# A change to a kernel

A Trainium2 kernel in raw Bass. Each change is traced through the code before it is run; then its result is given, and at the end why.

## The inputs

The reference program's inputs, by name, type and shape:

~~~text
x: float32 [2, 512, 128]
ctx_1024: float32 [2, 154, 128]
mask_BxSxS2_bk0: bool [2, 512, 154]
L0_xattn_Wq: float32 [128, 128]
L0_xattn_bq: float32 [128]
L0_xattn_Wk: float32 [128, 128]
L0_xattn_bk: float32 [128]
L0_xattn_Wv: float32 [128, 128]
L0_xattn_bv: float32 [128]
L0_xattn_Wo: float32 [128, 128]
L0_xattn_bo: float32 [128]
L0_ffn_gate_w: float32 [8, 128]
L0_ffn_ln_w: float32 [128]
L0_ffn_ln_b: float32 [128]
L0_ffn_fc1s: float32 [8, 512, 128]
L0_ffn_b1s: float32 [8, 512]
L0_ffn_fc2s: float32 [8, 128, 512]
L0_ffn_b2s: float32 [8, 128]
L1_xattn_W_attn: float32 [128, 256]
L1_ffn_Wr: float32 [128, 32]
L1_ffn_br: float32 [32]
L1_ffn_Wg_s: float32 [128, 64]
L1_ffn_bg_s: float32 [64]
L1_ffn_Wu_s: float32 [128, 64]
L1_ffn_bu_s: float32 [64]
L1_ffn_Wd_s: float32 [64, 128]
L1_ffn_bd_s: float32 [128]
L1_ffn_Wg: float32 [32, 128, 64]
L1_ffn_bg: float32 [32, 64]
L1_ffn_Wu: float32 [32, 128, 64]
L1_ffn_bu: float32 [32, 64]
L1_ffn_Wd: float32 [32, 64, 128]
L1_ffn_bd: float32 [32, 128]
~~~

## The kernel

This version passes the check below. Parts that the changes do not touch are left out, as marked.

~~~python
from contextlib import ExitStack
import numpy as np
import concourse.bass as bass
from concourse import mybir
P = 128
D = 128
B, S = 2, 512
T = B * S // P
TB = T // B
SK = 154
HEADS, DH = 16, 8
HH = HEADS // 2
FLAT = HH * SK
NBLK = -(-FLAT // P)
HW = HH * DH
COMBOS = 2 * B
E0, F0 = 8, 512
FT = F0 // P
CAP = B * S // E0
E1, I1, TOP = 32, 64, 8
PAIRS = E1 // 2 + 1
LOOPS = PAIRS // 3
GW = 3 * P + P
REC = GW + 2
EPS = 1e-5
ROUGH_AT = (1, 3, 6, 7)
SECOND_PICKS = {0: (0, 2), 1: (2, 5), 2: (5, T)}
VGROUPS = ((0, 4), (4, 8), (8, NBLK))
SHIFTS = [28, 24, 20, 16, 12, 8, 4, 0]
MASKED = -3.0e38
NOSLOT = 200.0
# ... lines 32 to 36 left out
ALU = mybir.AluOpType
ACT = mybir.ActivationFunctionType
AX = mybir.AxisListType
PACK = {}
# ... lines 41 to 46 left out
NPACK = _at
def build(nc, x_d, ctx2_d, ctxk_d, mask_d, watt_d, ind_d, pack_d, rows_d, gate_d, fc1_d, fc2_d, wout_d, wr_d, rec_d,
          bd_d, out_d):
    with ExitStack() as ctx:
        def sb(name, shape, dt=F32):
            return ctx.enter_context(nc.sbuf_tensor(name, shape, dt))
        def sem(name):
            return ctx.enter_context(nc.semaphore(name))
# ... lines 55 to 67 left out
        bank = ctx.enter_context(nc.psum_tensor("bank", [P, 8, 512], F32))
# ... lines 69 to 75 left out
        watt = sb("watt", [P, 6, D])
# ... lines 77 to 83 left out
        def const(name):
            return pack[:, PACK[name][0]:PACK[name][1]]
# ... lines 86 to 89 left out
        qa, qb, ka, kb = lay(arena_a, ([P, 2, S], [P, 2, S], [P, 2, NBLK * P], [P, 2, NBLK * P]))
# ... lines 91 to 97 left out
        vraw, vaug, pT = lay(arena_c, ([P, NBLK, D], [P, B, 2, NBLK, P], [P, 3, S]))
        ind = pT[HW:HW + HH, :, :].rearrange("p a b -> p (a b)")[:, 0:NBLK * P]
        ygT, hid, aff, ex, left, wsel, wT, wrow, slotT, sm = lay(arena_c, (
            [P, E0 * P], [P, 2, FT, P], [P, T, E1], [P, T, E1], [P, T, E1], [P, T, E1], [E1, T * P],
            [2 * E0, E0 * P], [E0, T * P // 2], [P, T, SK]))
# ... lines 103 to 118 left out
        xn = sb("xn", [P, T, D])
# ... lines 120 to 122 left out
        khi, klo = lay(arena_e, ([P, 2, B, SK], [P, 2, B, SK]))
        ohi, olo = lay(arena_e, ([P, E0, D], [P, E0, D]))
        smax = sb("smax", [P, COMBOS * TB, HH])
        osb = sb("osb", [P, S])
        att = sb("att", [P, S])
        attT = sb("attT", [P, S])
        x1 = sb("x1", [P, T, D])
# ... lines 130 to 159 left out
        bias = sb("bias", [P, 3, 2])
        def f32(ap):
            return ap.bitcast(F32)
        L = {n: sem("ld_" + n) for n in ("x0", "x1", "ctx2", "watt", "pack", "rows", "gate", "fc1", "fc2", "ctxa",
                                          "ctxb", "mask", "wout", "wr", "bd", "ind")}
        names = """var_ready rstd_ready consts_ready xn_ready xnT_psum xnT_ready q_psum qhi_ready qlo_ready k_psum
        kT_ready khi_ready klo_ready ka_first kb_ind expanded v_psum vraw_ready vaug_ready rough_done max_done
        mT_psum mT_ready score_psum exp_done pv_done o_psum osb_ready rsum_done att_ready attT_ready proj_psum xbo_ready
        pad_zero x1_ready y0_ready y0T_psum y0T_ready logit_psum lgsub_ready lgexp_ready sc_ready screp_ready srep_psum srep_ready
        count_ready ok_ready nok_psum delta_ready prefix_ready cand_ready thr_psum gteq_ready pre_psum slot_ready
        pick_ready yh_ready yhi_ready ylo_ready res_ready gath_psum ygT_ready wrow_psum wrow_ready w_psum w_ready
        esel_ready slotT_psum slotT_ready slotb_psum fc1_psum hid_ready schi_ready sclo_ready
        fc2_psum ohi_ready olo_ready pickT_ready scat_psum scT_ready back_psum x2_ready
        y2_ready y2T_psum y2T_ready s1_psum keep_ready sm_ready negmax_ready p1_ready p1n_ready p1T_psum p1T_ready
        co_psum co_ready o1_psum x3_ready y3_ready y3T_psum y3T_ready y3hi_ready y3lo_ready
        lr_psum aff0_ready ex_ready wsel_ready wT_psum wT_ready w3_ready w3ones_ready bdhi_ready bdlo_ready rec_ready0 rec_ready1 rec_ready2 split_ready
        bias_ready rec_asked split_begun gate_psum upw_psum sil_ready gu_ready hh_ready hhi_ready hlo_ready down_done y_psum yT_ready
        warm_done outT_psum out_ready stored dve_chain""".split()
        Z = {n: sem(n) for n in names}
        block = ctx.enter_context(nc.Block())
        @block.sync
        def _(sp):
            sp.dma_start(x[:, 0:TB], x_d[:, 0:TB]).then_inc(L["x0"], 16)
            sp.dma_start(watt[:, :, :], watt_d).then_inc(L["watt"], 16)
            sp.dma_start(x[:, TB:], x_d[:, TB:]).then_inc(L["x1"], 16)
            sp.dma_start(rows[:, :], rows_d).then_inc(L["rows"], 16)
            sp.dma_start(gate[:, :], gate_d).then_inc(L["gate"], 16)
            sp.dma_start(fc1[:, :, :], fc1_d).then_inc(L["fc1"], 16)
            sp.dma_start(fc2[:, :, :, :], fc2_d).then_inc(L["fc2"], 16)
            sp.dma_start(mask[:, :, :], mask_d).then_inc(L["mask"], 16)
            sp.dma_start(ctxa[:, :, :], ctxk_d[0:P]).then_inc(L["ctxa"], 16)
            sp.dma_start(ctxb[:, :, :], ctxk_d[P:SK]).then_inc(L["ctxb"], 16)
            sp.dma_start(wout[:, :, :], wout_d).then_inc(L["wout"], 16)
            sp.dma_start(wr[:, :], wr_d).then_inc(L["wr"], 16)
            sp.dma_start(bd[:, :], bd_d).then_inc(L["bd"], 16)
            for n in range(3):
                sp.dma_start(rec[:, n, :], rec_d[n]).then_inc(Z["rec_ready%d" % n], 16)
            with sp.Fori(1, LOOPS) as m:
                for u in range(3):
                    sp.wait_ge(Z["split_ready"], m * 3 + (u - 2))
                    sp.sem_inc(Z["rec_asked"], 1)
                    sp.dma_start(rec[:, u, :], rec_d[bass.ds(m * 3 + u, 1)].rearrange("o p c -> (o p) c"))\
                        .then_inc(Z["rec_ready%d" % u], 16)
            for n in range(3 * LOOPS, PAIRS):
                sp.wait_ge(Z["split_ready"], n - 2)
                sp.dma_start(rec[:, n % 3, :], rec_d[n]).then_inc(Z["rec_ready%d" % (n % 3)], 16)
            for b in range(B):
                sp.wait_ge(Z["out_ready"], b + 1)
                sp.dma_start(out_d[:, b * TB:(b + 1) * TB], out[:, b * TB:(b + 1) * TB]).then_inc(Z["stored"], 16)
            sp.wait_ge(Z["stored"], 16 * B)
        @block.gpsimd
        def _(pool):
            rstds = [0]
            def rsqrt():
                rstds[0] += 1
                pool.wait_ge(Z["var_ready"], rstds[0])
                h = (rstds[0] - 1) % 2
                pool.tensor_tensor(rstd[:, h], vareps[:, h], neghalf[:, :], ALU.pow).then_inc(Z["rstd_ready"], 1)
# ... lines 218 to 220 left out
            pool.memset(ka[:, :, FLAT:].bitcast(F32), 0.0).then_inc(Z["pad_zero"], 1)
            pool.memset(kb[:, :, FLAT:].bitcast(F32), 0.0).then_inc(Z["pad_zero"], 1)
            pool.wait_ge(Z["consts_ready"], 3)
            rsqrt()
            pool.wait_ge(Z["rstd_ready"], 1)
            pool.wait_ge(Z["pad_zero"], 2)
            expansions = [0]
            def expand(dst, src, c, rows):
                b, g = c // 2, c % 2
                expansions[0] += 1
                if expansions[0] > 1:
                    pool.wait_ge(Z["expanded"], expansions[0] - 1)
                pool.tensor_tensor(dst[0:rows, c % 2, 0:FLAT].rearrange("p (h k) -> p h k", h=HH),
                                   f32(src[0:rows, g, b, None, :]).broadcast_to([rows, HH, SK]),
                                   const("headmask")[0:rows, :, None].broadcast_to([rows, HH, SK]),
                                   ALU.mult).then_inc(Z["expanded"], 1)
            def values(b):
                pool.wait_ge(Z["vraw_ready"], 3 * (b + 1))
                for g in range(2):
                    v = vaug[:, b, g, :, :].rearrange("p i (a h d) -> p i a h d", a=2, h=HH)
                    pool.tensor_tensor(v[:, :, g], vraw[:, :, g * HW:(g + 1) * HW].rearrange("p i (h d) -> p i h d", h=HH),
                                       vm[:, :, :, None].broadcast_to([P, NBLK, HH, DH]), ALU.mult)\
                        .then_inc(Z["vaug_ready"], 1)
            vm = const("vmask").rearrange("p (i h) -> p i h", i=NBLK)
            pool.wait_ge(Z["klo_ready"], 1)
            expand(kb, klo, 0, HW)
            pool.wait_ge(Z["expanded"], 1)
            for b in range(B):
                for g in range(2):
                    v = vaug[:, b, g, :, :].rearrange("p i (a h d) -> p i a h d", a=2, h=HH)
                    pool.tensor_copy(v[:, :, 1 - g], vm[:, :, :, None].broadcast_to([P, NBLK, HH, DH]))\
                        .then_inc(Z["pad_zero"], 1)
                if b == 0:
                    values(0)
                    expand(ka, khi, 1, P)
                    expand(kb, klo, 1, HW)
                    rsqrt()
            for c in range(2, COMBOS):
                if c == 2:
                    pool.wait_ge(L["x0"], 16)
                    pool.wait_ge(L["x1"], 16)
                    pool.tensor_tensor(x1[:, :, :], x[:, :, :], const("bo")[:, None, :].broadcast_to([P, T, D]),
                                       ALU.add).then_inc(Z["xbo_ready"], 1)
                pool.wait_ge(Z["o_psum"], c - 1)
                expand(ka, khi, c, P)
# ... lines 266 to 269 left out
            rsqrt()
            rsqrt()
            rsqrt()
            rsqrt()
            pool.wait_ge(Z["y0_ready"], 2 * TB)
            pool.tensor_tensor(res[:, :, :], x1[:, :, :], y0[:, :, :], ALU.add).then_inc(Z["res_ready"], 1)
            pool.memset(sm[:, :, :], MASKED).then_inc(Z["pad_zero"], 1)
            pool.wait_ge(Z["yhi_ready"], 1)
            pool.tensor_tensor(ylo[:, :, :], xn[:, :, :], f32(yhi[:, :, :]), ALU.subtract).then_inc(Z["ylo_ready"], 1)
            pool.wait_ge(Z["schi_ready"], 1)
            pool.tensor_tensor(schl[:, :, E0:], sc[:, :, :], f32(schl[:, :, 0:E0]), ALU.subtract)\
                .then_inc(Z["sclo_ready"], 1)
            pool.wait_ge(Z["gath_psum"], 2)
# ... lines 283 to 291 left out
            def split(u):
                pool.tensor_copy(whi[:, u, :], rec[:, u, 0:GW])\
                    .then_inc(Z["bias_ready"], 1)
                pool.tensor_copy(bias[:, u, :], rec[:, u, GW:REC]).then_inc(Z["bias_ready"], 1)
            def split_lo(u):
                pool.tensor_tensor(wlo[:, u, :], rec[:, u, 0:3 * P], f32(whi[:, u, 0:3 * P]), ALU.subtract)\
                    .then_inc(Z["split_ready"], 1)
# ... lines 299 to 320 left out
        def _(dve):
            chain = [0]
            def link(ins):
                chain[0] += 1
                ins.then_inc(Z["dve_chain"], 1)
                dve.wait_ge(Z["dve_chain"], chain[0])
            norms = [0]
            def measure(src, t0):
                h = norms[0] % 2
                norms[0] += 1
                for i in range(TB):
                    ins = dve.bn_stats(stats[:, h, i, :], src[:, t0 + i, :])
                link(ins)
                for i in range(TB):
                    ins = dve.bn_aggr(mv[:, h, i, :], stats[:, h, i, :])
                link(ins)
                dve.tensor_scalar_add(vareps[:, h], mv[:, h, :, 1], EPS).then_inc(Z["var_ready"], 1)
                return norms[0]
            def center(n, src, dst, t0, done):
                h = (n - 1) % 2
                dve.wait_ge(Z["rstd_ready"], n)
                for i in range(TB):
                    dve.tensor_scalar(dst[:, t0 + i, :], src[:, t0 + i, :], mv[:, h, i, 0:1], rstd[:, h, i:i + 1],
                                      ALU.subtract, ALU.mult).then_inc(Z[done], 1)
            def norm(src, dst, t0, done):
                center(measure(src, t0), src, dst, t0, done)
# ... lines 347 to 349 left out
            dve.wait_ge(Z["kT_ready"], 2)
            dve.tensor_copy(khi[:, :, :, :], kT[:, :, :, :]).then_inc(Z["khi_ready"], 1)
            dve.wait_ge(Z["khi_ready"], 1)
            dve.tensor_tensor(klo[:, :, :, :], kT[:, :, :, :], f32(khi[:, :, :, :]), ALU.subtract)\
# ... lines 354 to 358 left out
            def q_lo(c):
                dve.wait_ge(Z["qhi_ready"], 2 * c + 2)
                dve.scalar_tensor_tensor(qa[HW:P, c % 2, :], bank[HW:P, 6, :], const("bq")[HW:P, c % 2:c % 2 + 1],
                                         f32(qa[HW:P, c % 2, :]), ALU.add, ALU.subtract)\
                    .then_inc(Z["qlo_ready"], 1)
            def maxima(c, i):
                n = c * TB + i
                c0 = 3 * 512 * (i % 2) if c == 0 else 0
                dve.wait_ge(Z["rough_done"], n + 1)
                dve.tensor_reduce(smax[:, n, :], flat[:, c0:c0 + FLAT].rearrange("p (h k) -> p h k", h=HH), AX.X, ALU.max)\
                    .then_inc(Z["max_done"], 1)
            def normalise(c):
                g = c % 2
                own, other = slice(g * HW, (g + 1) * HW), slice((1 - g) * HW, (2 - g) * HW)
                dve.wait_ge(Z["osb_ready"], c + 1)
                if c >= 2:
                    dve.wait_ge(Z["attT_ready"], 1)
                dve.reciprocal(att[own, :], osb[other, :]).then_inc(Z["rsum_done"], 1)
                dve.wait_ge(Z["rsum_done"], c + 1)
                dve.tensor_tensor(att[own, :], osb[own, :], att[own, :], ALU.mult).then_inc(Z["att_ready"], 1)
            def residual(b):
                dve.wait_ge(Z["proj_psum"], b + 1)
                dve.wait_ge(Z["xbo_ready"], 1)
                v = x1[:, b * TB:(b + 1) * TB, :].rearrange("p t d -> p (t d)")
                dve.tensor_tensor(v, bank[:, 7, :], v, ALU.add).then_inc(Z["x1_ready"], 1)
            q_lo(0)
            for i in range(TB):
                maxima(0, i)
            dve.wait_ge(L["x1"], 16)
            norm(x, xn, TB, "xn_ready")
            dve.tensor_copy(trib[:, :], const("tri")).then_inc(Z["consts_ready"], 1)
            dve.tensor_copy(groupb[:, :], const("group")).then_inc(Z["consts_ready"], 1)
            def logit_bank(b):
                return bank[:, (2, 6)[b], 0:TB * E0].rearrange("p (t e) -> p t e", t=TB)
            def gate_shift(b):
                ts = slice(b * TB, (b + 1) * TB)
                dve.wait_ge(Z["logit_psum"], b + 1)
                link(dve.tensor_reduce(small[:, 0, ts], logit_bank(b), AX.X, ALU.max))
                dve.tensor_tensor(lg[:, ts], logit_bank(b), small[:, 0, ts, None].broadcast_to([P, TB, E0]), ALU.subtract)\
                    .then_inc(Z["lgsub_ready"], 1)
            def gate_scores(b):
                ts = slice(b * TB, (b + 1) * TB)
                dve.wait_ge(Z["lgexp_ready"], b + 1)
                link(dve.tensor_reduce(small[:, 1, ts], lg[:, ts], AX.X, ALU.add))
                link(dve.reciprocal(small[:, 2, ts], small[:, 1, ts]))
                dve.tensor_tensor(sc[:, ts], lg[:, ts], small[:, 2, ts, None].broadcast_to([P, TB, E0]), ALU.mult)\
                    .then_inc(Z["sc_ready"], 1)
                dve.wait_ge(Z["sc_ready"], b + 1)
                dve.tensor_copy(screp[:, ts], sc[:, ts, :, None].broadcast_to([P, TB, E0, P // E0]))\
                    .then_inc(Z["screp_ready"], 1)
            for c in range(COMBOS):
                if c + 1 < COMBOS:
                    q_lo(c + 1)
                    for i in range(TB):
                        if c and i == 1:
                            normalise(c - 1)
                        maxima(c + 1, i)
                    if c == 2:
                        residual(0)
            normalise(2)
            dve.wait_ge(Z["x1_ready"], 1)
            norm(x1, y0, 0, "y0_ready")
            dve.wait_ge(Z["y0_ready"], TB)
            norm(y0, xn, 0, "yh_ready")
            gate_shift(0)
            dve.wait_ge(L["mask"], 16)
            dve.tensor_scalar(keep[:, :, :], mask[:, :, :], 0.0, None, ALU.is_equal).then_inc(Z["keep_ready"], 1)
            gate_scores(0)
            normalise(COMBOS - 1)
            residual(1)
            dve.wait_ge(Z["x1_ready"], 2)
            norm(x1, y0, TB, "y0_ready")
            dve.wait_ge(Z["y0_ready"], T)
            n = measure(y0, TB)
            gate_shift(1)
            center(n, y0, xn, TB, "yh_ready")
            gate_scores(1)
            dve.memset(prefix[:, :], 0).then_inc(Z["prefix_ready"], 1)
            dve.wait_ge(Z["prefix_ready"], 1)
            dve.wait_ge(Z["srep_ready"], 2)
            for k, shift in enumerate(SHIFTS):
                c = const("cand0") if k == 0 else cand[:, :].bitcast(F32)
                if k:
# ... lines 442 to 451 left out
                else:
                    dve.tensor_scalar(delta[:, 0:1], nok, -1.0, None, ALU.add).then_inc(Z["delta_ready"], 1)
                dve.tensor_scalar(delta[:, 1:2], nok, -1.0, float(1 << shift), ALU.add, ALU.mult)\
                    .then_inc(Z["delta_ready"], 1)
# ... lines 456 to 479 left out
            def picks(g, t):
                n = E0 // 2
                for e in range(g * n, (g + 1) * n):
                    ins = dve.tensor_scalar(pick[:, t, e, :], const("iota"), slot[:, t, e:e + 1], None, ALU.is_equal)
                ins.then_inc(Z["pick_ready"], 1)
            def picks_turned(e):
                for b in range(B):
                    if b and e >= 2:
                        low_out(e - 2)
                    dve.wait_ge(Z["slotb_psum"], 2 * e + b + 1)
                    dve.tensor_scalar(pickT[:, e, b * S:(b + 1) * S], bank[:, 5, :], const("row"), None, ALU.is_equal)\
                        .then_inc(Z["pickT_ready"], 1)
            def slot_scores(g):
                dve.wait_ge(Z["w_psum"], g + 1)
                n = E0 // 2
                dve.tensor_copy(wslot[:, g * n:(g + 1) * n], bank[:, 1, 0:n]).then_inc(Z["w_ready"], 1)
            def low_out(e):
                dve.wait_ge(Z["ohi_ready"], e + 1)
                dve.scalar_tensor_tensor(olo[:, e, :], bank[:, 4, 0:D], wslot[:, e:e + 1], f32(ohi[:, e, :]),
                                         ALU.mult, ALU.subtract).then_inc(Z["olo_ready"], 1)
            for t in range(T):
                picks(0, t)
# ... lines 502 to 512 left out
            for b in range(B):
                dve.wait_ge(Z["back_psum"], b + 1)
                dve.tensor_tensor(half(x2, b), bank[:, b, :], half(res, b), ALU.add).then_inc(Z["x2_ready"], 1)
                dve.wait_ge(Z["x2_ready"], b + 1)
                n.append(measure(x2, b * TB))
            for b in range(B):
                center(n[b], x2, xn, b * TB, "y2_ready")
            dve.wait_ge(Z["keep_ready"], 1)
            dve.wait_ge(Z["pad_zero"], 2)
            for b in range(B):
                t0 = b * TB
                dve.wait_ge(Z["s1_psum"], b + 1)
                dve.copy_predicated(sm[:, t0:t0 + 3, :], keep[:, t0:t0 + 3, :],
                                    bank[:, 2 + 2 * b, 0:3 * SK].rearrange("p (t k) -> p t k", t=3))
                link(dve.copy_predicated(sm[:, t0 + 3, :], keep[:, t0 + 3, :], bank[:, 3 + 2 * b, 0:SK]))
# ... lines 528 to 539 left out
            for b in range(B):
                dve.wait_ge(Z["o1_psum"], b + 1)
                dve.tensor_tensor(half(x3, b), bank[:, 2 + 2 * b, :], half(x2, b), ALU.add).then_inc(Z["x3_ready"], 1)
                dve.wait_ge(Z["x3_ready"], b + 1)
                n.append(measure(x3, b * TB))
# ... lines 545 to 576 left out
            def hidden(k, c, u, first=False):
                dve.wait_ge(Z["sil_ready"], k + 1)
                dve.wait_ge(Z["upw_psum"], k + 1)
                dve.scalar_tensor_tensor(gu[:, c, :], bank[:, 2 + c, :], bias[:, u, 1:2], sil[:, c, :],
                                         ALU.add, ALU.mult).then_inc(Z["gu_ready"], 1)
                if not first:
                    low_hidden(k - 1, 1 - c)
                dve.wait_ge(Z["gu_ready"], k + 1)
                dve.tensor_tensor(hh[:, c, :], gu[:, c, :], bank[:, 4 + c, :], ALU.mult).then_inc(Z["hh_ready"], 1)
            def low_hidden(k, c):
                dve.wait_ge(Z["hhi_ready"], k + 1)
                dve.tensor_tensor(hlo[:, c, :], hh[:, c, :], f32(hhi[:, c, :]), ALU.subtract)\
                    .then_inc(Z["hlo_ready"], 1)
# ... lines 590 to 604 left out
        def _(act):
# ... lines 606 to 609 left out
            for g in range(2):
                act.wait_ge(Z["k_psum"], g + 1)
                act.activation(kT[:, g, :, :].rearrange("p b k -> p (b k)"), bank[:, 3 + g, 0:B * SK], ACT.Identity,
                               bias=const("bk")[:, g:g + 1]).then_inc(Z["kT_ready"], 1)
            def turned(b):
                act.wait_ge(Z["xnT_psum"], b + 1)
                act.copy(xnT[:, b * S:(b + 1) * S], bank[:, 6, :]).then_inc(Z["xnT_ready"], 1)
            def queries(c):
                act.wait_ge(Z["q_psum"], c + 1)
                bq = const("bq")[:, c % 2:c % 2 + 1]
                act.activation(qa[:, c % 2, :], bank[:, 6, :], ACT.Identity, bias=bq).then_inc(Z["qhi_ready"], 1)
                act.activation(qb[0:HW, c % 2, :], bank[0:HW, 6, :], ACT.Identity, bias=bq[0:HW])\
                    .then_inc(Z["qhi_ready"], 1)
            def values(b, r):
                if b and r == 0:
                    act.wait_ge(Z["vaug_ready"], 2 * b)
                i0, i1 = VGROUPS[r]
                act.wait_ge(Z["v_psum"], 3 * b + r + 1)
                act.copy(vraw[:, i0:i1, :].rearrange("p i d -> p (i d)"), bank[:, 6, 0:(i1 - i0) * P])\
                    .then_inc(Z["vraw_ready"], 1)
            def minus_max(c):
                act.wait_ge(Z["mT_psum"], c + 1)
                act.mul(qb[HW:HW + HH, c % 2, :], bank[0:HH, 7, :], -1.0).then_inc(Z["mT_ready"], 1)
            def with_bias(b):
                act.wait_ge(Z["att_ready"], 2 * (b + 1))
                act.activation(attT[:, :], att[:, :], ACT.Identity, bias=const("bv")).then_inc(Z["attT_ready"], 1)
            def outputs(c):
                act.wait_ge(Z["o_psum"], c + 1)
                if c:
                    act.wait_ge(Z["att_ready"], c)
                act.copy(osb[:, :], bank[:, 5, :]).then_inc(Z["osb_ready"], 1)
            def gate_input(b):
                act.wait_ge(Z["y0T_psum"], b + 1)
                act.copy(xnT[:, b * S:(b + 1) * S], bank[:, b, :]).then_inc(Z["y0T_ready"], 1)
            def gate_exp(b):
                act.wait_ge(Z["lgsub_ready"], b + 1)
                v = lg[:, b * TB:(b + 1) * TB, :]
                act.activation(v, v, ACT.Exp).then_inc(Z["lgexp_ready"], 1)
            def gate_rows(b):
                act.wait_ge(Z["srep_psum"], b + 1)
                act.copy(srep[:, b * S:(b + 1) * S], bank[:, 3 + b, :]).then_inc(Z["srep_ready"], 1)
            turned(0)
            queries(0)
            act.wait_ge(L["ind"], 16)
            act.wait_ge(Z["pad_zero"], 2)
            for n in range(2):
                act.copy(kb[HW:HW + HH, n, :], ind).then_inc(Z["kb_ind"], 1)
            for r in range(3):
                values(0, r)
            minus_max(0)
            for c in range(COMBOS):
                for i in range(NBLK):
                    n = c * NBLK + i
                    act.wait_ge(Z["score_psum"], n + 1)
                    if n >= 3:
                        act.wait_ge(*((Z["o_psum"], (n - 2) // NBLK) if (n - 2) % NBLK == 0 else
                                      (Z["pv_done"], n - 2 - (n - 3) // NBLK)))
                    elif n == 0:
# ... lines 668 to 670 left out
                    if c and i == 0:
                        outputs(c - 1)
                    if c + 1 < COMBOS and i == 0:
                        queries(c + 1)
                    if c == 3 and i == 7:
                        gate_input(0)
                    if c == 0 and i == 4:
                        turned(1)
                    if c == 1 and i in (2, 4, 6):
                        values(1, i // 2 - 1)
                    if c == 2 and i == 5:
                        with_bias(0)
                    if c + 1 < COMBOS and i == 8:
                        minus_max(c + 1)
            gate_exp(0)
            outputs(COMBOS - 1)
            gate_rows(0)
            with_bias(1)
            gate_input(1)
            gate_exp(1)
            gate_rows(1)
            act.wait_ge(Z["yh_ready"], T)
            act.copy(yhi[:, :, :], xn[:, :, :]).then_inc(Z["yhi_ready"], 1)
            act.wait_ge(Z["sc_ready"], 2)
            act.copy(schl[:, :, 0:E0], sc[:, :, :]).then_inc(Z["schi_ready"], 1)
            act.copy(esel[:, :].rearrange("p (e j) -> p e j", e=E0), ident[0:E0, 0:E0, None].broadcast_to([E0, E0, P]))\
                .then_inc(Z["esel_ready"], 1)
            act.activation(warm[:, :], neghalf[:, 0:1], ACT.Gelu_apprx_tanh).then_inc(Z["warm_done"], 1)
            for b in range(B):
                act.wait_ge(Z["slotT_psum"], b + 1)
                act.copy(slotT[:, b * S:(b + 1) * S], bank[0:E0, 6 + b, :]).then_inc(Z["slotT_ready"], 1)
            def gathered(g):
                cs = slice(g * S, (g + 1) * S)
                act.wait_ge(Z["gath_psum"], g + 1)
                act.activation(ygT[:, cs], bank[:, 0, :], ACT.Identity, bias=const("ln_b"), scale=const("ln_w"))\
                    .then_inc(Z["ygT_ready"], 1)
                act.wait_ge(Z["wrow_psum"], g + 1)
                act.copy(wrow[:, cs], bank[0:2 * E0, 1, :]).then_inc(Z["wrow_ready"], 1)
            def high_out(e):
                act.wait_ge(Z["fc2_psum"], e + 1)
                act.wait_ge(Z["w_ready"], 1 + 2 * e // E0)
                act.activation(ohi[:, e, :], bank[:, 4, 0:D], ACT.Copy, scale=wslot[:, e:e + 1])\
                    .then_inc(Z["ohi_ready"], 1)
# ... lines 714 to 750 left out
            def silu(k, c, u):
                act.wait_ge(Z["gate_psum"], k + 1)
                act.activation(sil[:, c, :], bank[:, c, :], ACT.Silu, bias=bias[:, u, 0:1]).then_inc(Z["sil_ready"], 1)
            def high_hidden(k, c, free=True):
                act.wait_ge(Z["hh_ready"], k + 1)
                if free:
                    act.wait_ge(Z["down_done"], k - 1)
                act.copy(hhi[:, c, :], hh[:, c, :]).then_inc(Z["hhi_ready"], 1)
            def act_step(k, c, u, free=True):
                act.wait_ge(Z["hh_ready"], k - 1)
                silu(k, c, u)
                high_hidden(k - 1, 1 - c, free)
# ... lines 763 to 782 left out
        def _(pe):
            def turn(dst, src, n=P):
                return pe.transpose(dst, src, ident[0:n, 0:n])
            free6 = [None]
            def take6(sem_, count):
                if free6[0]:
                    pe.wait_ge(*free6[0])
                free6[0] = (sem_, count)
# ... lines 791 to 796 left out
            def turned(b):
                take6(Z["xnT_ready"], b + 1)
                pe.wait_ge(Z["xn_ready"], TB * (b + 1))
                for i in range(TB):
                    ins = turn(bank[:, 6, i * P:(i + 1) * P], xn[:, b * TB + i, :])
                ins.then_inc(Z["xnT_psum"], 1)
            def queries(c):
                b, g = c // 2, c % 2
                take6(Z["qlo_ready"], c + 1)
                pe.wait_ge(Z["xnT_ready"], b + 1)
                pe.matmul(bank[:, 6, :], watt[:, g, :], xnT[:, b * S:(b + 1) * S], start=True, stop=True)\
                    .then_inc(Z["q_psum"], 1)
            def values(b, r):
                take6(Z["vraw_ready"], 3 * b + r + 1)
                i0, i1 = VGROUPS[r]
                for i in range(i0, i1):
                    o = (P * i) % SK
                    ins = pe.matmul(bank[:, 6, (i - i0) * D:(i - i0 + 1) * D], ctx2[:, b, o:o + P], watt[:, 4, :],
                                    start=True, stop=True)
                ins.then_inc(Z["v_psum"], 1)
            chunks = ((0, 512), (512, 1024), (1024, FLAT))
            def rough(c, i):
                n = c * TB + i
                c0 = 0
                if c:
                    pe.wait_ge(Z["max_done"], n)
                else:
                    c0 = 3 * 512 * (i % 2)
                    if i >= 2:
                        pe.wait_ge(Z["max_done"], i - 1)
                if i == 0:
                    pe.wait_ge(Z["qlo_ready"], c + 1)
                    if c:
                        pe.wait_ge(Z["expanded"], 2 * c)
                    else:
                        pe.wait_ge(Z["ka_first"], 1)
                for k0, k1 in chunks:
                    ins = pe.matmul(flat[:, c0 + k0:c0 + k1], qa[:, c % 2, i * P:(i + 1) * P], ka[:, c % 2, k0:k1],
                                    start=True, stop=True)
                ins.then_inc(Z["rough_done"], 1)
            def maxima(c):
                pe.wait_ge(Z["max_done"], TB * (c + 1))
                if c:
                    pe.wait_ge(Z["mT_ready"], c)
                if c == 3:
                    pe.wait_ge(Z["x1_ready"], 1)
                for i in range(TB):
                    ins = turn(bank[0:HH, 7, i * P:(i + 1) * P], smax[:, c * TB + i, :])
                ins.then_inc(Z["mT_psum"], 1)
            def scores(c, i):
# ... lines 847 to 849 left out
                if i == 0:
                    pe.wait_ge(Z["qhi_ready"], 2 * c + 2)
                    pe.wait_ge(Z["mT_ready"], c + 1)
                    pe.wait_ge(Z["expanded"], 2 * c + 1)
                    if c == 0:
                        pe.wait_ge(Z["kb_ind"], 2)
                        pe.wait_ge(Z["pad_zero"], 2)
                cols = slice(i * P, (i + 1) * P)
                pe.matmul(bank[:, 3 + n % 2, :], ka[:, c % 2, cols], qa[:, c % 2, :], start=True, stop=False)
                pe.matmul(bank[:, 3 + n % 2, :], kb[0:HW + HH, c % 2, cols], qb[0:HW + HH, c % 2, :],
                          start=False, stop=True).then_inc(Z["score_psum"], 1)
            def attend(c, i):
                b, g, n = c // 2, c % 2, c * NBLK + i
                if i == 0:
                    pe.wait_ge(Z["vaug_ready"], 2 * (b + 1))
                    pe.wait_ge(Z["pad_zero"], 2 + 2 * (b + 1))
                    if c:
                        pe.wait_ge(Z["osb_ready"], c)
                pe.wait_ge(Z["exp_done"], n + 1)
                ins = pe.matmul(bank[:, 5, :], vaug[:, b, g, i, :], pT[:, n % 3, :], start=(i == 0),
                                stop=(i == NBLK - 1))
                ins.then_inc(Z["o_psum"] if i == NBLK - 1 else Z["pv_done"], 1)
            def project(b):
                pe.wait_ge(Z["attT_ready"], b + 1)
                pe.wait_ge(Z["mT_ready"], 3 if b == 0 else 4)
                for i in range(TB):
                    ins = pe.matmul(bank[:, 7, i * P:(i + 1) * P], attT[:, i * P:(i + 1) * P], watt[:, 5, :],
                                    start=True, stop=True)
                ins.then_inc(Z["proj_psum"], 1)
            def gate_turn(b):
                pe.wait_ge(Z["y0_ready"], TB * (b + 1))
                for i in range(TB):
                    ins = turn(bank[:, b, i * P:(i + 1) * P], y0[:, b * TB + i, :])
                ins.then_inc(Z["y0T_psum"], 1)
            def logits(b):
                pe.wait_ge(L["gate"], 16)
                pe.wait_ge(Z["y0T_ready"], b + 1)
                for i in range(TB):
                    t = b * TB + i
                    ins = pe.matmul(bank[:, (2, 6)[b], i * E0:(i + 1) * E0], xnT[:, t * P:(t + 1) * P], gate[:, :],
                                    start=True, stop=True)
                ins.then_inc(Z["logit_psum"], 1)
            def score_rows(b):
                pe.wait_ge(Z["screp_ready"], b + 1)
                for i in range(TB):
                    ins = turn(bank[:, 3 + b, i * P:(i + 1) * P], screp[:, b * TB + i].rearrange("p e j -> p (e j)"))
                ins.then_inc(Z["srep_psum"], 1)
            turned(0)
            queries(0)
# ... lines 899 to 904 left out
            for c in range(COMBOS):
                for i in range(NBLK):
                    if c * NBLK + i + 1 < COMBOS * NBLK:
                        scores(c + (i + 1) // NBLK, (i + 1) % NBLK)
                    if c + 1 < COMBOS:
                        if i == 0:
                            queries(c + 1)
                        if i in ROUGH_AT:
                            rough(c + 1, ROUGH_AT.index(i))
                    if c == 0 and i == 4:
                        turned(1)
                    if c == 1 and i in (2, 4, 6):
                        values(1, i // 2 - 1)
                    if c == 2 and i == 7:
                        project(0)
                    if c == 3 and i == 6:
# ... lines 921 to 926 left out
            score_rows(0)
            project(1)
            gate_turn(1)
            logits(1)
            score_rows(1)
            pe.wait_ge(Z["consts_ready"], 5)
            pe.wait_ge(Z["x1_ready"], 2)
            for k in range(len(SHIFTS)):
                pe.wait_ge(Z["ok_ready"], k + 1)
                if k:
                    pe.wait_ge(Z["delta_ready"], 2 * k)
                pe.matmul(bank[:, 7, 0:1], groupb[:, :], okb[:, :], start=True, stop=True).then_inc(Z["nok_psum"], 1)
            pe.wait_ge(Z["prefix_ready"], len(SHIFTS) + 1)
            turn(bank[:, 6, 0:P], prefix[:, :].bitcast(F32).broadcast_to([P, P])).then_inc(Z["thr_psum"], 1)
            pe.wait_ge(Z["gteq_ready"], 2)
            pv = bank[:, 6, 0:2 * T * E0].rearrange("p (k t e) -> p k t e", k=2, t=T)
# ... lines 943 to 977 left out
            def slot_scores(g):
                n = E0 // 2
                pe.wait_ge(Z["wrow_ready"], g + 1)
                for j in range(n):
                    e = g * n + j
                    ins = pe.matmul(bank[:, 1, j:j + 1], wrow[:, e * P:(e + 1) * P],
                                    const("esel")[0:2 * E0, e:e + 1], start=True, stop=True)
                ins.then_inc(Z["w_psum"], 1)
            def slots_of(e, b):
                pe.wait_ge(Z["slotT_ready"], b + 1)
                pe.wait_ge(Z["esel_ready"], 1)
                if e or b:
                    pe.wait_ge(Z["pickT_ready"], 2 * e + b)
                pe.matmul(bank[:, 5, :], esel[:, e * P:(e + 1) * P], slotT[:, b * S:(b + 1) * S],
                          start=True, stop=True).then_inc(Z["slotb_psum"], 1)
            def first_layer(e):
                pe.wait_ge(Z["ygT_ready"], 1 + 2 * e // E0)
                if e >= 2:
                    pe.wait_ge(Z["hid_ready"], FT * (e - 1))
                for f in range(FT):
                    ins = pe.matmul(bank[:, 2 + e % 2, f * P:(f + 1) * P], fc1[:, e, f * P:(f + 1) * P],
                                    ygT[:, e * P:(e + 1) * P], start=True, stop=True)
                ins.then_inc(Z["fc1_psum"], 1)
            def second_layer(e):
                pe.wait_ge(Z["hid_ready"], FT * (e + 1))
                if e:
                    pe.wait_ge(Z["olo_ready"], e)
                pe.matmul(bank[:, 4, 0:D], onesrow[:, :], rows[0:1, e * D:(e + 1) * D], start=True, stop=False)
                for f in range(FT):
                    ins = pe.matmul(bank[:, 4, 0:D], hid[:, e % 2, f, :], fc2[:, e, f, :], start=False,
                                    stop=(f == FT - 1))
                ins.then_inc(Z["fc2_psum"], 1)
            def scatter(e):
                pe.wait_ge(Z["olo_ready"], e + 1)
                pe.wait_ge(Z["pickT_ready"], 2 * (e + 1))
                for b in range(B):
                    cs = slice(b * S, (b + 1) * S)
                    pe.matmul(bank[:, 6 + b, :], ohi[:, e, :], pickT[:, e, cs], start=(e == 0), stop=False)
                    ins = pe.matmul(bank[:, 6 + b, :], olo[:, e, :], pickT[:, e, cs], start=False, stop=(e == E0 - 1))
                    if e == E0 - 1:
                        ins.then_inc(Z["scat_psum"], 1)
# ... lines 1019 to 1082 left out
            def gate_and_up(c, u):
                cs = slice(c * S, (c + 1) * S)
                for j in range(2):
                    w = slice(j * P, (j + 1) * P)
                    d = bank[:, 2 * j + c, :]
                    pe.matmul(d, whi[:, u, w], y3hi[:, cs], start=True, stop=False)
                    pe.matmul(d, whi[:, u, w], y3lo[:, cs], start=False, stop=False)
                    ins = pe.matmul(d, wlo[:, u, w], y3hi[:, cs], start=False, stop=True)
                    if j == 0:
                        ins.then_inc(Z["gate_psum"], 1)
            def router_weights(c, u):
                pe.matmul(bank[:, 4 + c, :], whi[0:3 * E1, u, 3 * P:GW], w3[:, c * S:(c + 1) * S],
                          start=True, stop=True).then_inc(Z["upw_psum"], 1)
# ... lines 1096 to 1113 left out
            def down(k, c, u, last=False):
                pe.wait_ge(Z["hhi_ready"], k + 1)
                w = slice(2 * P, 3 * P)
                d = bank[:, 6 + c, :]
                pe.matmul(d, whi[:, u, w], hhi[:, c, :], start=False, stop=False, skip_group_check=True)
                pe.matmul(d, wlo[:, u, w], hhi[:, c, :], start=False, stop=False, skip_group_check=True)
                pe.wait_ge(Z["hlo_ready"], k + 1)
                ins = pe.matmul(d, whi[:, u, w], hlo[:, c, :], start=False, stop=last, skip_group_check=True)
                ins.then_inc(Z["y_psum"] if last else Z["down_done"], 1)
# ... lines 1123 to 1172 left out
def kernel(**inputs):
# ... lines 1174 to 1221 left out
    args = [nc.dram_tensor(k, v.shape, mybir.dt.from_np(v.dtype), kind="ExternalInput").ap()
            for k, v in arrays.items()]
    out = nc.dram_tensor("out_0", (P, T, D), F32, kind="ExternalOutput").ap()
# ... lines 1225 to 1228 left out
~~~

## The check

Each version is built for the chip and then run in the instruction-level simulator with its race detector on. The run must end, and the outputs must be finite and agree with the reference within bounds. A version can fail by a data race, a semaphore race, a deadlock, NaN or inf, wrong values, a read of memory that it has not written, or a refusal by the build. The simulator fills memory that was never written with NaN and refuses most reads of bytes that still belong to an earlier tile.

## Change 1, to the kernel above

~~~diff
--- before.py
+++ after.py
@@ -165,7 +165,7 @@
         names = """var_ready rstd_ready consts_ready xn_ready xnT_psum xnT_ready q_psum qhi_ready qlo_ready k_psum
         kT_ready khi_ready klo_ready ka_first kb_ind expanded v_psum vraw_ready vaug_ready rough_done max_done
         mT_psum mT_ready score_psum exp_done pv_done o_psum osb_ready rsum_done att_ready attT_ready proj_psum xbo_ready
-        pad_zero x1_ready y0_ready y0T_psum y0T_ready logit_psum lgsub_ready lgexp_ready sc_ready screp_ready srep_psum srep_ready
+        pad_zero ones_ready sm_filled x1_ready y0_ready y0T_psum y0T_ready logit_psum lgsub_ready lgexp_ready sc_ready screp_ready srep_psum srep_ready
         count_ready ok_ready nok_psum delta_ready prefix_ready cand_ready thr_psum gteq_ready pre_psum slot_ready
         pick_ready yh_ready yhi_ready ylo_ready res_ready gath_psum ygT_ready wrow_psum wrow_ready w_psum w_ready
         esel_ready slotT_psum slotT_ready slotb_psum fc1_psum hid_ready schi_ready sclo_ready
@@ -177,6 +177,10 @@
         warm_done outT_psum out_ready stored dve_chain""".split()
         Z = {n: sem(n) for n in names}
         block = ctx.enter_context(nc.Block())
+        def indicators(copy, b, g):
+            v = vaug[:, b, g, :, :].rearrange("p i (a h d) -> p i a h d", a=2, h=HH)
+            mask_ = const("vmask").rearrange("p (i h) -> p i h", i=NBLK)
+            copy(v[:, :, 1 - g], mask_[:, :, :, None].broadcast_to([P, NBLK, HH, DH])).then_inc(Z["ones_ready"], 1)
         @block.sync
         def _(sp):
             sp.dma_start(x[:, 0:TB], x_d[:, 0:TB]).then_inc(L["x0"], 16)
@@ -244,17 +248,13 @@
             vm = const("vmask").rearrange("p (i h) -> p i h", i=NBLK)
             pool.wait_ge(Z["klo_ready"], 1)
             expand(kb, klo, 0, HW)
-            pool.wait_ge(Z["expanded"], 1)
-            for b in range(B):
-                for g in range(2):
-                    v = vaug[:, b, g, :, :].rearrange("p i (a h d) -> p i a h d", a=2, h=HH)
-                    pool.tensor_copy(v[:, :, 1 - g], vm[:, :, :, None].broadcast_to([P, NBLK, HH, DH]))\
-                        .then_inc(Z["pad_zero"], 1)
-                if b == 0:
-                    values(0)
-                    expand(ka, khi, 1, P)
-                    expand(kb, klo, 1, HW)
-                    rsqrt()
+            expand(ka, khi, 1, P)
+            expand(kb, klo, 1, HW)
+            pool.wait_ge(Z["expanded"], 3)
+            values(0)
+            for g in range(2):
+                indicators(pool.tensor_copy, 1, g)
+            rsqrt()
             for c in range(2, COMBOS):
                 if c == 2:
                     pool.wait_ge(L["x0"], 16)
@@ -273,7 +273,7 @@
             rsqrt()
             pool.wait_ge(Z["y0_ready"], 2 * TB)
             pool.tensor_tensor(res[:, :, :], x1[:, :, :], y0[:, :, :], ALU.add).then_inc(Z["res_ready"], 1)
-            pool.memset(sm[:, :, :], MASKED).then_inc(Z["pad_zero"], 1)
+            pool.memset(sm[:, :, :], MASKED).then_inc(Z["sm_filled"], 1)
             pool.wait_ge(Z["yhi_ready"], 1)
             pool.tensor_tensor(ylo[:, :, :], xn[:, :, :], f32(yhi[:, :, :]), ALU.subtract).then_inc(Z["ylo_ready"], 1)
             pool.wait_ge(Z["schi_ready"], 1)
@@ -367,25 +367,24 @@
                 dve.wait_ge(Z["rough_done"], n + 1)
                 dve.tensor_reduce(smax[:, n, :], flat[:, c0:c0 + FLAT].rearrange("p (h k) -> p h k", h=HH), AX.X, ALU.max)\
                     .then_inc(Z["max_done"], 1)
-            def normalise(c):
+            def normalise(c, c0=0, c1=S):
                 g = c % 2
                 own, other = slice(g * HW, (g + 1) * HW), slice((1 - g) * HW, (2 - g) * HW)
                 dve.wait_ge(Z["osb_ready"], c + 1)
                 if c >= 2:
                     dve.wait_ge(Z["attT_ready"], 1)
-                dve.reciprocal(att[own, :], osb[other, :]).then_inc(Z["rsum_done"], 1)
-                dve.wait_ge(Z["rsum_done"], c + 1)
-                dve.tensor_tensor(att[own, :], osb[own, :], att[own, :], ALU.mult).then_inc(Z["att_ready"], 1)
-            def residual(b):
-                dve.wait_ge(Z["proj_psum"], b + 1)
+                dve.reciprocal(att[own, c0:c1], osb[other, c0:c1]).then_inc(Z["rsum_done"], 1)
+                dve.wait_ge(Z["rsum_done"], c + 1 + (c0 > 0))
+                dve.tensor_tensor(att[own, c0:c1], osb[own, c0:c1], att[own, c0:c1], ALU.mult)\
+                    .then_inc(Z["att_ready"], 1)
+            def residual(b, c0=0, c1=S):
+                dve.wait_ge(Z["proj_psum"], b + 1 + (c0 > 0))
                 dve.wait_ge(Z["xbo_ready"], 1)
-                v = x1[:, b * TB:(b + 1) * TB, :].rearrange("p t d -> p (t d)")
-                dve.tensor_tensor(v, bank[:, 7, :], v, ALU.add).then_inc(Z["x1_ready"], 1)
+                v = x1[:, b * TB:(b + 1) * TB, :].rearrange("p t d -> p (t d)")[:, c0:c1]
+                dve.tensor_tensor(v, bank[:, 7, c0:c1], v, ALU.add).then_inc(Z["x1_ready"], 1)
             q_lo(0)
             for i in range(TB):
                 maxima(0, i)
-            dve.wait_ge(L["x1"], 16)
-            norm(x, xn, TB, "xn_ready")
             dve.tensor_copy(trib[:, :], const("tri")).then_inc(Z["consts_ready"], 1)
             dve.tensor_copy(groupb[:, :], const("group")).then_inc(Z["consts_ready"], 1)
             def logit_bank(b):
@@ -413,6 +412,9 @@
                         if c and i == 1:
                             normalise(c - 1)
                         maxima(c + 1, i)
+                        if c == 0 and i == 1:
+                            dve.wait_ge(L["x1"], 16)
+                            norm(x, xn, TB, "xn_ready")
                     if c == 2:
                         residual(0)
             normalise(2)
@@ -424,15 +426,17 @@
             dve.wait_ge(L["mask"], 16)
             dve.tensor_scalar(keep[:, :, :], mask[:, :, :], 0.0, None, ALU.is_equal).then_inc(Z["keep_ready"], 1)
             gate_scores(0)
-            normalise(COMBOS - 1)
-            residual(1)
-            dve.wait_ge(Z["x1_ready"], 2)
+            for c0, c1 in ((0, S // 2), (S // 2, S)):
+                normalise(COMBOS - 1, c0, c1)
+            for c0, c1 in ((0, S // 2), (S // 2, S)):
+                residual(1, c0, c1)
+            dve.wait_ge(Z["x1_ready"], 3)
             norm(x1, y0, TB, "y0_ready")
             dve.wait_ge(Z["y0_ready"], T)
             n = measure(y0, TB)
             gate_shift(1)
+            gate_scores(1)
             center(n, y0, xn, TB, "yh_ready")
-            gate_scores(1)
             dve.memset(prefix[:, :], 0).then_inc(Z["prefix_ready"], 1)
             dve.wait_ge(Z["prefix_ready"], 1)
             dve.wait_ge(Z["srep_ready"], 2)
@@ -518,7 +522,7 @@
             for b in range(B):
                 center(n[b], x2, xn, b * TB, "y2_ready")
             dve.wait_ge(Z["keep_ready"], 1)
-            dve.wait_ge(Z["pad_zero"], 2)
+            dve.wait_ge(Z["sm_filled"], 1)
             for b in range(B):
                 t0 = b * TB
                 dve.wait_ge(Z["s1_psum"], b + 1)
@@ -630,9 +634,10 @@
             def minus_max(c):
                 act.wait_ge(Z["mT_psum"], c + 1)
                 act.mul(qb[HW:HW + HH, c % 2, :], bank[0:HH, 7, :], -1.0).then_inc(Z["mT_ready"], 1)
-            def with_bias(b):
-                act.wait_ge(Z["att_ready"], 2 * (b + 1))
-                act.activation(attT[:, :], att[:, :], ACT.Identity, bias=const("bv")).then_inc(Z["attT_ready"], 1)
+            def with_bias(b, c0=0, c1=S):
+                act.wait_ge(Z["att_ready"], 2 * (b + 1) + (c0 > 0))
+                act.activation(attT[:, c0:c1], att[:, c0:c1], ACT.Identity, bias=const("bv"))\
+                    .then_inc(Z["attT_ready"], 1)
             def outputs(c):
                 act.wait_ge(Z["o_psum"], c + 1)
                 if c:
@@ -654,6 +659,8 @@
             act.wait_ge(Z["pad_zero"], 2)
             for n in range(2):
                 act.copy(kb[HW:HW + HH, n, :], ind).then_inc(Z["kb_ind"], 1)
+            for g in range(2):
+                indicators(act.copy, 0, g)
             for r in range(3):
                 values(0, r)
             minus_max(0)
@@ -685,7 +692,8 @@
             gate_exp(0)
             outputs(COMBOS - 1)
             gate_rows(0)
-            with_bias(1)
+            for c0, c1 in ((0, S // 2), (S // 2, S)):
+                with_bias(1, c0, c1)
             gate_input(1)
             gate_exp(1)
             gate_rows(1)
@@ -862,7 +870,7 @@
                 b, g, n = c // 2, c % 2, c * NBLK + i
                 if i == 0:
                     pe.wait_ge(Z["vaug_ready"], 2 * (b + 1))
-                    pe.wait_ge(Z["pad_zero"], 2 + 2 * (b + 1))
+                    pe.wait_ge(Z["ones_ready"], 2 * (b + 1))
                     if c:
                         pe.wait_ge(Z["osb_ready"], c)
                 pe.wait_ge(Z["exp_done"], n + 1)
@@ -870,12 +878,14 @@
                                 stop=(i == NBLK - 1))
                 ins.then_inc(Z["o_psum"] if i == NBLK - 1 else Z["pv_done"], 1)
             def project(b):
-                pe.wait_ge(Z["attT_ready"], b + 1)
-                pe.wait_ge(Z["mT_ready"], 3 if b == 0 else 4)
-                for i in range(TB):
+                pe.wait_ge(Z["mT_ready"], 3 + b)
+                for i in range(TB):
+                    half = b and i >= TB // 2
+                    pe.wait_ge(Z["attT_ready"], b + 1 + half)
                     ins = pe.matmul(bank[:, 7, i * P:(i + 1) * P], attT[:, i * P:(i + 1) * P], watt[:, 5, :],
                                     start=True, stop=True)
-                ins.then_inc(Z["proj_psum"], 1)
+                    if i == TB - 1 or (b and i == TB // 2 - 1):
+                        ins.then_inc(Z["proj_psum"], 1)
             def gate_turn(b):
                 pe.wait_ge(Z["y0_ready"], TB * (b + 1))
                 for i in range(TB):
@@ -930,7 +940,7 @@
             logits(1)
             score_rows(1)
             pe.wait_ge(Z["consts_ready"], 5)
-            pe.wait_ge(Z["x1_ready"], 2)
+            pe.wait_ge(Z["x1_ready"], 3)
             for k in range(len(SHIFTS)):
                 pe.wait_ge(Z["ok_ready"], k + 1)
                 if k:
~~~

### Trace

1. The hunks in order.
 - Names: `ones_ready` and `sm_filled` added.
 - New helper `indicators(copy, b, g)` writes the constant half of `vaug` and increments `ones_ready`.
 - Pool prologue: expansions 2 and 3 move ahead of `values(0)`; pool keeps `indicators` for b=1 only; `rsqrt()` follows.
 - `sm` memset now increments `sm_filled`.
 - DVE `normalise` and `residual` take a column range; the waits on `rsum_done` and `proj_psum` gain `(c0 > 0)`.
 - The second `norm(x, ...)` moves into the combo loop, after `maxima(1, 1)`.
 - The last combo runs in two halves; `x1_ready` reaches 3.
 - `gate_scores(1)` moves ahead of `center`.
 - The wait before `copy_predicated` becomes `sm_filled`.
 - ACT: `with_bias` in halves; `indicators(act.copy, 0, g)`.
 - PE: `attend` waits on `ones_ready`; `project` waits per i and, for b=1, increments `proj_psum` twice; the wait on `x1_ready` becomes 3.

2. `ones_ready` has two producers. Can the pool's two increments meet the PE's wait for 2 before ACT has written b=0? ACT issues `indicators(act.copy, 0, g)` and then `values(0, r)`. The pool's `values(0)` waits `vraw_ready` >= 3, and its indicators come after that. The Trainium skill calls the ScalarE queue strict FIFO, and each increment is attached to its own instruction. The ACT pair therefore precedes the third `vraw_ready`, and the pool pair follows it: counts 1, 2 come from ACT and 3, 4 from the pool. For b=1 the wait is 4, which needs all of them. Closed.

3. Are the ACT copies legal and is their input present? Output `v[:, :, 1 - g]` is [P, NBLK, HH, DH] in SBUF; the input is `vmask` from `pack`, broadcast on the last dim. ACT has already read `const("bq")` from the same pack in `queries(0)`. The pool writes half `g`, ACT half `1 - g`, so the bytes are disjoint. PE waits both `vaug_ready` 2 and `ones_ready` 2. Closed.

4. `pad_zero` loses the four vaug increments and the sm increment. The remaining printed waits are for 2, which the two memsets of `ka` and `kb` supply. `sm_filled` gets one increment, from the sm memset, and DVE waits for 1. Closed on the printed lines.

5. Pool expansions: kb slot 0 makes `expanded` 1, ka slot 1 makes 2, kb slot 1 makes 3, the same numbering as before. `rough(1, 0)` waits 2, `scores(1, 0)` waits 3, and `expand` for c=2 waits 3. Source `khi` precedes `klo_ready`. Slot 1 is disjoint from slot 0, and ACT's kb rows begin at HW, beyond the pool's rows. Closed.

6. Can the moved norm deadlock? TB is 8/2 = 4, so `maxima(1, 0)` and `maxima(1, 1)` need `rough_done` 5 and 6, which PE issues at i=1 and i=3. `rough(1, 1)` needs `max_done` 5, from `maxima(1, 0)`. DVE then runs norm number 2 and waits `rstd_ready` 2, from the pool after `values(0)`; that needs `vraw_ready` 3, which ACT raises before its combo loop. PE asks for `xn_ready` 8 only in `turned(1)` at i=4, after `rough(1, 1)`. `rough(1, 2)` at i=6 needs `max_done` 6, already issued before the norm. No cycle shows. The buffers `stats` and `mv` use h=1, as before. Closed.

7. Semaphore counts of the split last combo. `rsum_done` stands at 3 after combos 0 to 2; the halves wait 4 and 5. `att_ready` becomes 4 and 5; `with_bias(1, 0, 256)` waits 4 and `with_bias(1, 256, 512)` waits 5. `attT_ready` becomes 2 and 3. In `project(1)`, `half` is False for i=0, 1 and True for i=2, 3, so the waits are 2, 2, 3, 3. Columns 0:256 match i=0, 1. `proj_psum` becomes 1 for b=0, 2 after i=1 of b=1 and 3 after i=3. The residual halves wait 2 and 3. `x1_ready` reaches 3, which DVE and PE both require. All counts agree.

8. Does `with_bias(1)` overwrite `attT` while `project(0)` reads it? `with_bias(1)` waits `att_ready` 4, raised by DVE after `residual(0)`, which waited `proj_psum` 1. The Trainium skill states that matmuls complete in program order. Closed.

9. Now bank 7 during the last combo. PE writes it per i: `pe.matmul(bank[:, 7, i * P:(i + 1) * P], ...)`. DVE reads `bank[:, 7, c0:c1]` in `residual(1, 0, 256)` after `proj_psum` >= 2. That increment sits on i=1. Is anything holding i=2 and i=3 until DVE has finished, or holding DVE until those end?
 - PE before i=2: only `pe.wait_ge(Z["attT_ready"], 3)`. This follows from `att_ready` 5, the second `normalise` half, which DVE issues before the first residual half. It does not depend on that residual.
 - DVE before the first residual half: `proj_psum` 2 and `xbo_ready` 1. Neither waits for `attT_ready` 3 or `proj_psum` 3.
 So the matmuls for columns 256:512 and the DVE read of columns 0:256 are unordered, in the same bank and on all 128 partitions. Bytes do not overlap: floats 0 to 255 against 256 to 511.

10. Do disjoint columns make this safe? The Trainium skill's PSUM page says no: a TensorE write and a VectorE access to one bank × quadrant at once collide even at disjoint columns, and the rule is to guard by bank × quadrant. Each bank is 512 fp32, so 0:512 of index 7 is exactly one bank, not two. The previous code took `proj_psum` once, after all four matmuls, and read afterwards; that ordering is lost for b=1.

11. Is overlap plausible in time? After the second `normalise` half, ACT's second `with_bias` runs, then two matmuls. Meanwhile, the first `with_bias` and matmuls i=0, 1 release DVE's first residual half, a 256-element read. The two chains run one stage apart, so the windows are close. Even without overlap in one schedule, no semaphore orders them, which a race detector that tracks banks would report.

12. `gate_scores(1)` before `center`: it waits `lgexp_ready` 2, raised by ACT after `logits(1)`, which needs `y0_ready` 8 and `y0T_ready` 2. None needs the centred xn. `mv[:, h]` from `measure(y0, TB)` is not rewritten before `center`. Closed.

13. Ranking: waits, counts and value flow all hold, and no deadlock, stale byte or unwritten byte appears. The one fault is the unordered PE write and DVE read of bank 7 between the halves of combo 3, present on every schedule as missing ordering. The forecast is a report of a PSUM bank conflict; the residual doubt is whether the detector works by bank or only by overlapping bytes.

Verdict before the run: it fails with a data race (chance of passing: 23 in 100).

### Result

The version failed with a data race.

~~~text
PsumBankConflict: PSUM bank conflict (core 0): PE WRITE(bank) and the earlier DVE READ(bank) both use PSUM bank 7, partitions 0-31, and nothing orders them: the earlier instruction is DVE instruction #96 and engine PE is only synchronized with DVE instructions through #95.
Prior Instruction I-422 : DVE TensorTensor wait:S[xbo_ready]>=1 out=[dt.float32@x1_set+512:[[1024, 128], [1, 256]]] in=[dt.float32@bank_set+3584:[[4096, 128], [1, 256]], dt.float32@x1_set+512:[[1024, 128], [1, 256]]] op=AluOpType.add  update:S[x1_ready]++1
Current Instruction I-1781 :  PE Matmult wait:S[attT_ready]>=3 out=[dt.float32@bank_set+3840:[[4096, 128], [1, 128]]] in=[dt.float32@watt_set+640:[[768, 128], [1, 128]], dt.float32@attT_set+256:[[512, 128], [1, 128]]] start_tensor_calc=True stop_tensor_calc=True tile_size=(128, 128) tile_position=(0, 0) 
~~~

## Trying a fix

Step 9 found it: I-1781 is the `i == 2` matmul of `project(1)`, waiting only for `attT_ready` 3, and I-422 is the first half of `residual(1)`, DVE #96. PE must wait for that read's own increment, `x1_ready` 2; this keeps both halves.

~~~diff
--- before.py
+++ after.py
@@ -883,4 +883,6 @@
                     half = b and i >= TB // 2
                     pe.wait_ge(Z["attT_ready"], b + 1 + half)
+                    if half:
+                        pe.wait_ge(Z["x1_ready"], 2)
                     ins = pe.matmul(bank[:, 7, i * P:(i + 1) * P], attT[:, i * P:(i + 1) * P], watt[:, 5, :],
                                     start=True, stop=True)
~~~

`residual(0)` gives `x1_ready` 1 and the first half of `residual(1)` gives 2, so the matmuls for columns 256:512 follow that read, and the second read already follows them through `proj_psum` 3. No cycle appears: the first half needs only `proj_psum` 2, raised before the new wait, and `xbo_ready`. The remaining risk is a second fault in the other moved lines, or a left-out wait that relied on an old `pad_zero` count. Chance of passing: 87 in 100.

The patched version passed the check.

The run confirms that ordering PE behind the first residual read ends the conflict and that no other fault shows; the patched version was not run on a chip. The patch cures the fault and gives up the overlap of matmuls i=2 and i=3 with that read. "PE must wait for that read's own increment" is too strong: by the printed lines the second half could use bank 5, whose reader `outputs(3)` precedes `attT_ready` 3.

## Why change 1 failed

The rule, stated by the message and the Trainium skill's PSUM page, is that two engines must be ordered per bank and 32-partition quadrant, even at disjoint columns. The kernel before the change had one increment after all four matmuls, and its single residual waited for it.

On a chip, overlapping accesses raise `PSUM_COLLISION` and can corrupt the read, by the same page; that was not run.

The trace in hindsight. Steps 9 and 10 decided it and hold. The result settles the doubt in step 13: the checker works by bank, since columns 0 to 255 and 256 to 511 share no bytes. Step 4 was limited to printed waits on `pad_zero`, and the left-out lines were not needed. The trace named no second fault, and the run of the patched version showed none.

To carry over. When a stage that fills one PSUM bank is split so that another engine reads the first part early, check that the remaining matmuls are ordered against that read, or give the parts separate banks or separate quadrants. Disjoint columns of one bank and quadrant do not suffice.
